# A change to a kernel

A Trainium2 kernel in raw Bass for eight cores. Each change is traced through the code before it is run; then its result is given, and at the end why.

## The inputs

From the reference program:

~~~python
kernel_name = 'mk_prb_d1_jaxref_1024_f3efc2'
def setup_inputs(seed: int = 0):
    np.random.seed(seed)
    _w = jnp.asarray
    def _L0_attn_setup():
        import jax, jax.numpy as jnp
        import numpy as np
        NUM_HEADS = 16
        DIM = 1024
        HARMONICS = 32
        B, L = (2, 2048)
        def holo_linear(x, basis, phase, amp):
            resonance = jnp.einsum('bli,hi->blh', x, basis)
            w = amp * jnp.cos(phase)
            return jnp.einsum('blh,oh->blo', resonance, w)
        key = jax.random.key(seed)
        ks = jax.random.split(key, 13)
        two_pi = 2.0 * np.pi
        def make_proj(k0, k1):
            basis = jax.random.normal(k0, (HARMONICS, DIM), dtype=jnp.float32)
            basis = basis / jnp.linalg.norm(basis, axis=1, keepdims=True)
            phase = jax.random.normal(k1, (DIM, HARMONICS), dtype=jnp.float32) * two_pi
            amp = jnp.ones((DIM, HARMONICS), dtype=jnp.float32) / HARMONICS
            return (basis, phase, amp)
        x = jax.random.normal(ks[0], (B, L, DIM), dtype=jnp.float32)
        bq, pq, aq = make_proj(ks[1], ks[2])
        bk, pk, ak = make_proj(ks[3], ks[4])
        bv, pv, av = make_proj(ks[5], ks[6])
        bo, po, ao = make_proj(ks[7], ks[8])
        return {'x': x, 'basis_q': bq, 'phase_q': pq, 'amp_q': aq, 'basis_k': bk, 'phase_k': pk, 'amp_k': ak, 'basis_v': bv, 'phase_v': pv, 'amp_v': av, 'basis_o': bo, 'phase_o': po, 'amp_o': ao}
    _L0_attn_in = _L0_attn_setup()
    def _L0_ffn_setup():
        import jax, jax.numpy as jnp
        import numpy as np
        B, S, D = (1, 2048, 1024)
        E, K, F = (8, 2, 1408)
        NS = 2
        SCALE = 2.5
        def _swiglu_mlp(x, wg, wu, wd):
            return jax.nn.silu(x @ wg) * (x @ wu) @ wd
        key = jax.random.key(seed)
        ks = jax.random.split(key, 8)
        s = 0.02
        return {'hidden_states': jax.random.normal(ks[0], (B, S, D), jnp.float32), 'gate_w': jax.random.normal(ks[1], (E, D), jnp.float32) * s, 'w_gate': jax.random.normal(ks[2], (E, D, F), jnp.float32) * s, 'w_up': jax.random.normal(ks[3], (E, D, F), jnp.float32) * s, 'w_down': jax.random.normal(ks[4], (E, F, D), jnp.float32) * s, 'sw_gate': jax.random.normal(ks[5], (D, F * NS), jnp.float32) * s, 'sw_up': jax.random.normal(ks[6], (D, F * NS), jnp.float32) * s, 'sw_down': jax.random.normal(ks[7], (F * NS, D), jnp.float32) * s}
    _L0_ffn_in = _L0_ffn_setup()
    _d = {
        "L0_attn_x": _L0_attn_in["x"],
        "L0_attn_basis_q": _L0_attn_in["basis_q"],
        "L0_attn_phase_q": _L0_attn_in["phase_q"],
        "L0_attn_amp_q": _L0_attn_in["amp_q"],
        "L0_attn_basis_k": _L0_attn_in["basis_k"],
        "L0_attn_phase_k": _L0_attn_in["phase_k"],
        "L0_attn_amp_k": _L0_attn_in["amp_k"],
        "L0_attn_basis_v": _L0_attn_in["basis_v"],
        "L0_attn_phase_v": _L0_attn_in["phase_v"],
        "L0_attn_amp_v": _L0_attn_in["amp_v"],
        "L0_attn_basis_o": _L0_attn_in["basis_o"],
        "L0_attn_phase_o": _L0_attn_in["phase_o"],
        "L0_attn_amp_o": _L0_attn_in["amp_o"],
        "L0_ffn_gate_w": _L0_ffn_in["gate_w"],
        "L0_ffn_w_gate": _L0_ffn_in["w_gate"],
        "L0_ffn_w_up": _L0_ffn_in["w_up"],
        "L0_ffn_w_down": _L0_ffn_in["w_down"],
        "L0_ffn_sw_gate": _L0_ffn_in["sw_gate"],
        "L0_ffn_sw_up": _L0_ffn_in["sw_up"],
        "L0_ffn_sw_down": _L0_ffn_in["sw_down"],
    }
    _x0 = _d["L0_attn_x"]
    _d["L0_attn_x"] = jax.random.normal(jax.random.fold_in(jax.random.key(seed), 1), (8, 2048, 1024), dtype=_x0.dtype)
    del _x0
    return _d
~~~

## The kernel

This version passes the check below. Parts that the changes do not touch are left out, as marked.

~~~python
import numpy as np
from contextlib import ExitStack
import concourse.bass as bass
import concourse.mybir as mybir
from concourse.bass_utils import run_bass_kernel_spmd
F32 = mybir.dt.float32
BF16 = mybir.dt.bfloat16
I32 = mybir.dt.int32
U32 = mybir.dt.uint32
AF = mybir.ActivationFunctionType
ALU = mybir.AluOpType
AX = mybir.AxisListType.X
T = 2048
D = 1024
NC8 = 8
NT = 16
NTG = 4
HARM = 32
E = 8
FE = 1408
NFM = 11
# ... lines 22 to 28 left out
MAIN_T = 8
OV = 4
# ... lines 31 to 36 stand in the diff
PX_STEP = 24
OH_STEP = 40
def tiles_of(u):
    return MAIN_T if u < E else OV_T
def tile0(u):
    return u * MAIN_T if u < E else E * MAIN_T + (u - E) * OV_T
# ... lines 43 to 48 left out
    for k, it in enumerate(items):
        into[first + (k * (last - first)) // n].append(it)
def fill_plan():
    plan = [[] for _ in range(NSTEP + 1)]
    def gu(half):
# ... lines 54 to 58 left out
    def down(tg):
# ... lines 60 to 81 left out
        self.at = {}
# ... lines 83 to 89 left out
    def up(self, *event):
        self.n += 1
        if event:
            self.marks.at[(self.name,) + event] = self.n
        return self.n
def build_once(M):
# ... lines 96 to 101 left out
    amp = {p: nc.dram_tensor(f"amp_{p}", [D, HARM], F32, kind="ExternalInput")
           for p in "qkvo"}
    gate_w_h = nc.dram_tensor("gate_w", [E, D], F32, kind="ExternalInput")
    w_gate_h = nc.dram_tensor("w_gate", [E, D, FE], F32, kind="ExternalInput")
    w_up_h = nc.dram_tensor("w_up", [E, D, FE], F32, kind="ExternalInput")
    w_down_h = nc.dram_tensor("w_down", [E, FE, D], F32, kind="ExternalInput")
    sw_gate_h = nc.dram_tensor("sw_gate", [D, 2 * FE], F32, kind="ExternalInput")
    sw_up_h = nc.dram_tensor("sw_up", [D, 2 * FE], F32, kind="ExternalInput")
# ... lines 110 to 115 stand in the diff
    K0 = 204800
    ident_bf = at("ident_bf", [128, 128], BF16, K0)
    ident_f = at("ident_f", [128, 128], F32, K0 + 256)
    wTo = at("wTo", [128, D], BF16, K0 + 768)
    Cpad = at("Cpad", [128, 4 * 128], BF16, K0 + 2816)
    rv = at("rv", [128, NT * HARM], BF16, K0 + 3840)
    ones32 = at("ones32", [128, 32], BF16, K0 + 4864)
    bias = at("bias", [128, 1], F32, K0 + 4928)
    lg_all = at("lg_all", [128, 128], F32, K0 + 4960)
    idxG = at("idxG", [128, NTILE], I32, K0 + 5472)
# ... lines 126 to 139 stand in the diff
    Pt = [at(f"Pt{b}", [128, 1024], BF16, 176128 + 2048 * b) for b in range(4)]
    resO = at("resO", [128, T], BF16, 184320)
# ... lines 142 to 184 left out
    Q2 = Q1 + 64 * len(c16)
    i16 = [at(f"i16_{k}", [128, 16], I32, Q2 + 64 * k) for k in range(2)]
    Q3 = Q2 + 128
    wbf = [at(f"wbf{k}", [128, 16], BF16, Q3 + 32 * k) for k in range(6)]
    Q4 = Q3 + 192
    e8 = ("n", "ov", "vo", "bo", "t", "e", "e8")
    E8 = {n: at("e_" + n, [128, 8], F32, Q4 + 32 * k) for k, n in enumerate(e8)}
    Q5 = Q4 + 32 * len(e8)
    v32 = ("ind", "t", "u", "vi")
    V32 = {n: at("v_" + n, [128, OV * E], F32, Q5 + 128 * k) for k, n in enumerate(v32)}
    Q6 = Q5 + 128 * len(v32)
    v4 = ("any", "ev", "mv", "t")
    V4 = {n: at("v4_" + n, [128, OV], F32, Q6 + 32 * k) for k, n in enumerate(v4)}
# ... lines 198 to 205 stand in the diff
    tq2 = at("tq2", [128, NTILE], F32, Q7 + 1184)
    iotaT = at("iotaT", [128, NTILE], F32, Q7 + 1504)
    Q8 = Q7 + 1824
    mb = at("mb", [128, 128], BF16, Q8)
    low = at("low", [128, 128], BF16, Q8 + 256)
    ones128 = at("ones128", [128, 128], BF16, Q8 + 512)
# ... lines 212 to 228 stand in the diff
    q_lg = s0.enter_context(nc.psum_tensor("q_lg", [128, 512], F32))
    q_rq = s0.enter_context(nc.psum_tensor("q_rq", [128, 512], F32))
# ... lines 231 to 242 left out
    dn_bank = (p_dn, p_gu[2], p_gu[1], p_gu[0], p_dn, p_gu[2], p_dn, p_gu[2])
# ... lines 244 to 247 left out
    before = {}
    held = [None, None]
    for s, it in flat:
        b = bank_of(it)
        before[it] = held[b]
# ... lines 253 to 261 left out
    with ExitStack() as st_sem:
        def sem(name):
            return st_sem.enter_context(nc.semaphore(name))
        pe_done = sem("pe_done")
        vec_done = sem("vec_done")
        act_done = sem("act_done")
        pool_done = sem("pool_done")
        phases_in = sem("phases_in")
        basis_in = sem("basis_in")
        x_in = [sem(f"x_in{b}") for b in range(4)]
        xn_sent = [sem(f"xn_sent{b}") for b in range(2)]
        gu_in = [sem(f"gu_in{b}") for b in range(3)]
        dw_in = sem("dw_in")
# ... lines 275 to 283 stand in the diff
                    e.wait_ge(act_done, M["act", "hi", i - 4])
                    e.wait_ge(pool_done, M["pool", "xf", i - 4])
                e.dma_start(x_t[i % 4][:, :], x_h[i * 128:(i + 1) * 128, :]
                            ).then_inc(x_in[i % 4], 16)
                if i >= 3:
                    j = i - 3
                    e.wait_ge(act_done, M["act", "hi", j])
                    e.dma_start(xn_h[j * 128:(j + 1) * 128, :], hi_t[j % 2][:, :]
                                ).then_inc(xn_sent[j % 2], 16)
            for j in range(NT - 3, NT):
                e.wait_ge(act_done, M["act", "hi", j])
                e.dma_start(xn_h[j * 128:(j + 1) * 128, :], hi_t[j % 2][:, :]
                            ).then_inc(xn_sent[j % 2], 16)
            for i in range(2):
                e.dma_start(xo[i][:, :], x_h[i * 128:(i + 1) * 128, :]).then_inc(xo_in[i], 16)
            for i in range(NT):
                b = i % 2
                e.wait_ge(vec_done, M["vec", "evac", ("D", i, 1, 2)])
                e.dma_start(out_h[i * 128:(i + 1) * 128, :], xo[b][:, :]
                            ).then_inc(out_sent[b], 16)
                if i + 2 < NT:
# ... lines 305 to 320 stand in the diff
            for k, p in enumerate("qkvo"):
# ... lines 322 to 331 left out
            for i in range(NT):
                b = i % 2
                g.wait_ge(vec_done, M["vec", "stat", i])
                if i >= 2:
                    g.wait_ge(pool_done, M["pool", "lo", i - 2])
                C.up("xf", i)
                g.tensor_scalar(xf_t[b][:, :], x_t[i % 4][:, :], rs_t[b][:, :], nm_t[b][:, :],
                                ALU.mult, ALU.add).then_inc(pool_done, 1)
                g.wait_ge(pool_done, C.n)
# ... lines 341 to 344 left out
                g.tensor_tensor(lo_t[b][:, :], xf_t[b][:, :], hi_t[b][:, :], ALU.subtract
                                ).then_inc(pool_done, 1)
# ... lines 347 to 350 left out
            for name, tile, pat, mult, first in (
                    ("idxB", v3(R_["idxB"]), [[0, 16], [1, 8]], 0, int(BIG)),
                    ("iotaR", R_["iotaR"][:, :], [[1, 128]], 0, 0),
                    ("iotaP", iotaP[:, :], [[0, 1]], 1, 0),
                    ("lop1", lop1[:, :], [[0, 1]], 1, 1),
                    ("e", E8["e"][:, :], [[1, 8]], 0, 0),
# ... lines 357 to 364 stand in the diff
                     [[0, OV], [128, OV_T]], 0, 0)):
                C.up("route_consts")
                g.iota(tile, pat, base=first, channel_multiplier=mult,
                       allow_small_or_imprecise_dtypes=True).then_inc(pool_done, 1)
            for k in range(3, 2 * NGRP):
                kk = k - 3
                half, c = kk // NGRP, (kk % NGRP) * 2 + 1
                g.wait_ge(pe_done, M["pe", "item", ("U", c, 2 * half + 1)])
                load_group(k)
                if k == 8:
                    g.wait_ge(vec_done, M["vec", "tables"])
                    g.wait_ge(pe_done, M["pe", "item", ("OH", NT - 1)])
                    for q in range(2):
                        g.dma_start(
                            Dw[:, q * 11 * D:(q + 1) * 11 * D].rearrange("p (c d) -> p c d", c=11),
                            sw_down_h[q * FE:(q + 1) * FE, :].rearrange("(c p) d -> p c d", p=128)
                        ).then_inc(dw_in, 16)
            def load_gu(u):
                b = u % 2
                if u < E:
                    for w, h in ((wG, w_gate_h), (wU, w_up_h)):
# ... lines 386 to 446 stand in the diff
                for t in range(tiles_of(u)):
# ... lines 448 to 459 stand in the diff
                if C.n:
                    v.wait_ge(vec_done, C.n)
            v.wait_ge(pool_done, M["pool", "iota2d"])
# ... lines 463 to 468 left out
            C.up()
            v.memset(ones32[:], 1.0).then_inc(vec_done, 1)
            C.up()
            v.memset(wTo[:], 0.0).then_inc(vec_done, 1)
            C.up()
            v.memset(epsln[:], EPS_LN).then_inc(vec_done, 1)
            C.up("const")
            v.memset(Cpad[:], 0.0).then_inc(vec_done, 1)
# ... lines 477 to 650 left out
            def routing():
# ... lines 652 to 775 left out
                v.tensor_single_scalar(E8["ov"][:], E8["n"][:], 1024.0, ALU.is_gt
                                       ).then_inc(vec_done, 1)
# ... lines 778 to 782 left out
                v.tensor_tensor(E8["ov"][:], E8["ov"][:], E8["t"][:], ALU.add).then_inc(vec_done, 1)
# ... lines 784 to 789 left out
                    v.tensor_tensor(E8["vo"][:, e_:e_ + 1], E8["vo"][:, e_ - 1:e_],
                                    E8["ov"][:, e_ - 1:e_], ALU.add).then_inc(vec_done, 1)
                own()
                C.up()
                v.tensor_scalar(E8["bo"][:], E8["vo"][:], float(OV_T), float(E * MAIN_T - MAIN_T),
                                ALU.mult, ALU.add).then_inc(vec_done, 1)
# ... lines 796 to 805 left out
                    v.tensor_tensor(v3(wk), v3(mk), e3(E8["e8"]), ALU.mult).then_inc(vec_done, 1)
# ... lines 807 to 811 left out
                    v.tensor_tensor(v3(wk), v3(mk), e3(E8["bo"]), ALU.mult).then_inc(vec_done, 1)
# ... lines 813 to 845 left out
                for i in range(NT):
                    for k in range(2):
                        b_, s_, w_ = ("b1", "s1", "w1") if k == 0 else ("b2", "s2", "w2")
                        o = (2 * i + k) % 4
                        if i >= 2:
                            v.wait_ge(pe_done, M["pe", "item", ("OH", i - 2)])
# ... lines 852 to 858 left out
                        for q, val in enumerate(vals):
                            C.up("onehot", i)
                            v.tensor_scalar(V[o][:, q * NTILE:(q + 1) * NTILE],
                                            R_["iotaR"][:, 0:NTILE], c[s_][:, i:i + 1], val,
                                            ALU.is_equal, ALU.mult).then_inc(vec_done, 1)
                    if i:
                        v.wait_ge(pe_done, M["pe", "item", ("OH", i - 1)])
# ... lines 866 to 873 left out
                v.wait_ge(pe_done, M["pe", "item", ("OH", NT - 1)])
# ... lines 875 to 884 left out
                v.tensor_single_scalar(tq[:], accT[:, N:2 * N], 0.5, ALU.is_lt).then_inc(vec_done, 1)
# ... lines 886 to 895 left out
                v.scalar_tensor_tensor(tq2[:], tq[:], SKIP, tf[:], ALU.mult, ALU.add
                                       ).then_inc(vec_done, 1)
                own()
                C.up()
                v.tensor_scalar(tq[:], tq[:], iotaP[:, :], 0.0, ALU.mult, ALU.add
                                ).then_inc(vec_done, 1)
                own()
                C.up()
                v.tensor_copy(idxG[:], tq2[:]).then_inc(vec_done, 1)
                own()
                C.up()
                v.tensor_single_scalar(tq2[:], accT[:, N:2 * N], 0.5, ALU.is_lt
# ... lines 908 to 915 left out
                v.tensor_tensor(tf[:], tf[:], tq[:], ALU.add).then_inc(vec_done, 1)
# ... lines 917 to 938 left out
                vv = {n: V32[n].ap().rearrange("p (v e) -> p v e", e=8) for n in V32}
                def over_v(t_):
                    return bass.AP(t_, 0, [[8, 128], [0, OV], [1, 8]])
# ... lines 942 to 947 left out
                v.tensor_single_scalar(V32["ind"][:], V32["u"][:], 0.0, ALU.is_ge
                                       ).then_inc(vec_done, 1)
                C.up()
                v.tensor_tensor(vv["t"], vv["u"], over_v(E8["ov"]), ALU.is_lt).then_inc(vec_done, 1)
                own()
                C.up()
                v.tensor_tensor(V32["ind"][:], V32["ind"][:], V32["t"][:], ALU.mult
                                ).then_inc(vec_done, 1)
                own()
                C.up()
                v.tensor_reduce(V4["any"][:], vv["ind"], AX, ALU.add).then_inc(vec_done, 1)
                C.up()
                v.tensor_tensor(vv["t"], vv["ind"], over_v(E8["e"]), ALU.mult).then_inc(vec_done, 1)
                own()
                C.up()
                v.tensor_reduce(V4["ev"][:], vv["t"], AX, ALU.add).then_inc(vec_done, 1)
                C.up()
                v.tensor_scalar(V32["u"][:], V32["u"][:], -512.0, -1024.0, ALU.mult, ALU.add
# ... lines 966 to 969 left out
                v.tensor_tensor(vv["u"], vv["u"], over_v(E8["n"]), ALU.add).then_inc(vec_done, 1)
# ... lines 971 to 980 left out
                v.tensor_reduce(V4["mv"][:], vv["u"], AX, ALU.add).then_inc(vec_done, 1)
# ... lines 982 to 995 left out
                v.tensor_scalar(tq[:], tq[:], 511.0, 1.0, ALU.mult, ALU.add).then_inc(vec_done, 1)
                own()
                C.up()
                v.tensor_copy(ntil[:], tq[:]).then_inc(vec_done, 1)
                yield
                C.up()
                v.tensor_scalar(V4["any"][:], V4["any"][:], -SKIP, SKIP, ALU.mult, ALU.add
                                ).then_inc(vec_done, 1)
                own()
# ... lines 1005 to 1027 stand in the diff
                v.wait_ge(pe_done, M["pe", "item", it])
                if it[0] == "G":
# ... lines 1030 to 1033 left out
                    v.scalar_tensor_tensor(silu_t[:], tanh_t[:], 1.0, p_f[0][:, :], ALU.add,
                                           ALU.mult).then_inc(vec_done, 1)
                elif it[0] == "U":
                    _, c, tg = it
                    own()
                    if c == 0 and tg < 2:
                        for b in range(2):
                            v.wait_ge(xn_sent[b], 16 * NT // 2)
                        v.wait_ge(pool_done, M["pool", "lo", NT - 1])
                        v.wait_ge(act_done, M["act", "xnT", NT - 1])
                    if c == 0 and tg >= 2:
                        v.wait_ge(pe_done, M["pe", "item", ("D", (tg - 2) * 4 + 3, 1, 2)])
                    C.up("evac", it)
                    v.scalar_tensor_tensor(hS[tg % 2][:, c * 512:(c + 1) * 512], silu_t[:], 0.5,
                                           p_f[1][:, :], ALU.mult, ALU.mult).then_inc(vec_done, 1)
# ... lines 1049 to 1060 left out
            def head_group(q):
                gq = q % 4
                v.wait_ge(pe_done, M["pe", "pv", q * 16 + 15])
                if gq == 0 and q:
                    v.wait_ge(pe_done, M["pe", "item", ("R", q // 4 - 1)])
# ... lines 1066 to 1069 left out
                v.tensor_copy(U[:, gq * 512:(gq + 1) * 512], p_pv[:, :]).then_inc(vec_done, 1)
# ... lines 1071 to 1075 left out
                v.tensor_tensor(U[:, gq * 512:(gq + 1) * 512], U[:, gq * 512:(gq + 1) * 512],
                                sum_t[:], ALU.mult).then_inc(vec_done, 1)
# ... lines 1078 to 1088 left out
            for u in range(NUNIT):
                for blk in range(blocks_of(u)):
                    for cf in range(NFM):
                        k = blk * NFM + cf
                        v.wait_ge(act_done, M["act", "silu", u, k])
# ... lines 1094 to 1099 stand in the diff
                                        sg[k % 2][:, :], p_gu[k % 3][1], ALU.mult
                                        ).then_inc(vec_done, 1)
# ... lines 1102 to 1113 stand in the diff
            def own():
                if C.n:
                    s.wait_ge(act_done, C.n)
# ... lines 1117 to 1123 left out
            def transposed(i):
# ... lines 1125 to 1134 left out
                s.activation(loT[b][:, :], q_lo[:, :], AF.Copy).then_inc(act_done, 1)
                if i % 4 == 3:
                    tg = i // 4
                    s.wait_ge(pe_done, M["pe", "rq", tg])
# ... lines 1139 to 1153 left out
            s.wait_ge(vec_done, M["vec", "const"])
# ... lines 1155 to 1179 left out
            for st in range(NSTEP):
                for pr in range(2):
                    k = 2 * st + pr
                    s.wait_ge(pe_done, M["pe", "sc", k])
# ... lines 1184 to 1188 left out
                    if pr == 0:
                        for it in plan[st]:
                            if it[0] == "G":
                                _, c, tg = it
                                s.wait_ge(pe_done, M["pe", "item", it])
# ... lines 1194 to 1201 left out
            for u in range(NUNIT):
                for blk in range(blocks_of(u)):
                    for cf in range(NFM):
# ... lines 1205 to 1208 left out
                        elif u:
                            s.wait_ge(vec_done, M["vec", "h", u - 1,
                                                  blocks_of(u - 1) * NFM - 1])
# ... lines 1212 to 1233 stand in the diff
                         p_dn[t % 2].bitcast(BF16).rearrange(
                             "p (c t) -> p c t", c=NC8), AF.Copy).then_inc(act_done, 1)
        def tensor(t):
            C = Count(M, "pe")
            t.wait_ge(vec_done, M["vec", "const"])
# ... lines 1239 to 1254 left out
            def logits(i):
# ... lines 1256 to 1269 left out
                if i % 4 == 3:
                    tg = i // 4
                    if tg:
                        t.wait_ge(act_done, M["act", "rq", tg - 1])
# ... lines 1274 to 1355 left out
            def item(it):
                if before[it] is not None and not (it[0] == "D" and it[3]):
                    t.wait_ge(vec_done, M["vec", "evac", before[it]])
                if it[0] in ("G", "U"):
                    kind, c, tg = it
# ... lines 1361 to 1388 left out
                else:
# ... lines 1390 to 1399 left out
                    if part == 2:
                        t.wait_ge(vec_done, M["vec", "evac", ("R", tg)])
# ... lines 1402 to 1440 left out
            for it in plan[NSTEP]:
                item(it)
            M.at["pe", "merged"] = C.n
            one = t.alloc_register("one")
            t.reg_mov(one, 1)
            ncol = t.alloc_register("ncol")
# ... lines 1447 to 1457 stand in the diff
                        t.wait_ge(act_done, M["act", "y", last])
                    elif u == 1:
                        t.wait_ge(act_done, M["act", "xT", tile0(0) + tiles_of(0) - 2 + tt])
                    else:
                        for k in fill_end:
                            t.wait_ge(vec_done, M["vec", "evac", k])
                for c in range(NC8):
# ... lines 1465 to 1471 stand in the diff
            for tt in range(tiles_of(0)):
                transposes(tile0(0) + tt, 0, tt)
            for u in range(NUNIT):
                b = u % 2
                for blk in range(blocks_of(u)):
# ... lines 1477 to 1479 left out
                    for cf in range(NFM):
                        k = blk * NFM + cf
                        pb = p_gu[k % 3]
                        if k == 0:
                            t.wait_ge(wgu_in[b], 32 * (u // 2 + 1))
                            t.wait_ge(act_done, M["act", "xT", tile0(u) + tiles_of(u) - 1])
# ... lines 1486 to 1493 stand in the diff
                                mm = t.matmul(
                                    pb[m].shape_from_register(sh_blk),
                                    w[b][:, c * FE + cf * 128: c * FE + cf * 128 + 128],
                                    xTu(u)[:, x0:x0 + 512].shape_from_register(sh_blk),
# ... lines 1498 to 1508 stand in the diff
                    t.move_shape([sh_til], [[(one, ncol), (one, one), (one, one), (one, one)]])
                    blk = tt // 4
                    if tt % 4 == 0:
                        t.wait_ge(vec_done, M["vec", "h", u, blk * NFM + NFM - 1])
                    if tt == 0:
                        if u + 1 < NUNIT:
                            t.wait_ge(act_done, M["act", "xT",
                                                  tile0(u + 1) + tiles_of(u + 1) - 1])
                    for d in range(2):
                        if tt >= 4:
                            prev = a - 4 if tt < 6 else a - 2
                            t.wait_ge(vec_done, M["vec", "y", prev]) if d == 0 else \
                                t.wait_ge(act_done, M["act", "y", prev])
                        elif d == 0 and tt:
                            t.wait_ge(vec_done, M["vec", "h", u, blocks_of(u) * NFM - 1])
                        for c in range(NFM):
# ... lines 1525 to 1531 stand in the diff
                        mm.then_inc(pe_done, 1)
                M.at["pe", "down", u] = C.n
# ... lines 1534 to 1572 left out
~~~

## The check

Each version is built for the chip and then run in the instruction-level simulator with its race detector on. The run must end, and the outputs must be finite and agree with the reference within bounds. A version can fail by a data race, a semaphore race, a deadlock, NaN or inf, wrong values, a read of memory that it has not written, or a refusal by the build. The simulator fills memory that was never written with NaN and refuses most reads of bytes that still belong to an earlier tile. The race detector takes semaphore waits and drains, with what follows from them, as order. Queue order serves between TensorE's matmuls and transposes, except in the row-tile case below; on another engine it does not order a compute instruction's write after an earlier compute instruction's read, whatever the distance. It also counts as data races, when nothing orders them, two engines on one PSUM bank and 32-partition quadrant, reads included; two matmuls from different row tiles of one tiling mode into one bank and quadrant; and two Pool instructions in which different Q7 cores both read or both write the same 16 partitions, the cores being counted from each operand's start partition. A wait on an engine's compute instruction covers its earlier compute instructions. Most reads of SBUF or PSUM bytes last written under another tensor's name are refused, padding included.

## Change 1, to the kernel above

~~~diff
--- before.py
+++ after.py
@@ -31,6 +31,8 @@
 OV_T = 4
 NTILE = E * MAIN_T + OV * OV_T
 NUNIT = E + OV
+XN = 8
+YN = 4
 SKIP = 1048576.0
 NSTEP = 256
 NGRP = 11
@@ -110,6 +112,7 @@
     sw_down_h = nc.dram_tensor("sw_down", [2 * FE, D], F32, kind="ExternalInput")
     out_h = nc.dram_tensor("out", [T + 128, D], F32, kind="ExternalOutput")
     xn_h = nc.dram_tensor("xn", [T, D], BF16, kind="Internal")
+    kept = [nc.dram_tensor(f"kept_{n}", [E * 128, NC8 * FE], BF16, kind="Internal") for n in "gud"]
     base = (nc.sbuf_base + 31) // 32 * 32
     def at(name, shape, dtype, offset):
         return nc.alloc_sbuf_tensor_at(name, shape, dtype, offset=base + offset)
@@ -126,14 +129,14 @@
     idxS = at("idxS", [128, NTILE], I32, K0 + 5792)
     wsl = at("wsl", [128, NTILE], F32, K0 + 6112)
     idxWG = at("idxWG", [128, OV], I32, K0 + 6432)
-    idxWD = at("idxWD", [128, OV * NFM], I32, K0 + 6464)
+    idxO = at("idxO", [128, E], I32, K0 + 6464)
     nblk = at("nblk", [128, 2 * E + OV], I32, K0 + 6656)
     ntil = at("ntil", [128, NTILE], I32, K0 + 6752)
     xnT = at("xnT", [128, NC8 * T], BF16, 0)
     gring = [at(f"gring{b}", [128, 2 * NC8 * 256], BF16, 32768 + 8192 * b) for b in range(3)]
     rk4 = at("rk4", [128, T], BF16, 57344)
-    rq = at("rq", [HARM, T], BF16, 61440)
-    U = at("U", [128, 4 * 512], BF16, 65536)
+    rq = at("rq", [HARM, T], BF16, 65536)
+    U = at("U", [128, 4 * 512], BF16, 61440)
     A = [at(f"A{qb}", [128, 4 * 512], BF16, 69632 + 4096 * qb) for qb in range(NTG)]
     hS = [at(f"hS{b}", [128, NFS * 512], BF16, 86016 + 22528 * b) for b in range(2)]
     Dw = at("Dw", [128, NFS * D], BF16, 131072)
@@ -198,8 +201,6 @@
     Q7 = Q6 + 32 * len(v4)
     iotaP = at("iotaP", [128, 1], F32, Q7)
     lop1 = at("lop1", [128, 1], F32, Q7 + 32)
-    iotaC = at("iotaC", [128, OV * NFM], F32, Q7 + 64)
-    wd_f = at("wd_f", [128, OV * NFM], F32, Q7 + 256)
     nf = at("nf", [128, 2 * E + OV], F32, Q7 + 448)
     tf = at("tf", [128, NTILE], F32, Q7 + 544)
     tq = at("tq", [128, NTILE], F32, Q7 + 864)
@@ -212,17 +213,16 @@
     OHb = [at(f"OHb{k}", [128, 128], BF16, Q8 + 768 + 256 * k) for k in range(4)]
     V = [at(f"V{k}", [128, 5 * NTILE], BF16, Q8 + 1792 + 800 * k) for k in range(4)]
     accT = at("accT", [128, 5 * NTILE], F32, Q8 + 4992)
-    wG = [at(f"wG{b}", [128, NC8 * FE], BF16, 67584 * b) for b in range(2)]
-    wU = [at(f"wU{b}", [128, NC8 * FE], BF16, 67584 * b + 22528) for b in range(2)]
-    wD = [at(f"wD{b}", [128, NFM * D], BF16, 67584 * b + 45056) for b in range(2)]
-    xT0 = at("xT0", [128, NC8 * 1024], BF16, 69632)
-    xT1 = [at(f"xT1{b}", [128, NC8 * 1024], BF16, 135168 + 16384 * b) for b in range(2)]
-    hT = at("hT", [128, NFM * 1024], BF16, 167936)
-    xg = [at(f"xg{b}", [128, D], BF16, 190464 + 2048 * b) for b in range(2)]
-    y = [at(f"y{b}", [128, D], F32, 194560 + 4096 * b) for b in range(2)]
-    sg = [at(f"sg{b}", [128, 512], BF16, 202752 + 1024 * b) for b in range(2)]
+    wG = [at(f"wG{b}", [128, NC8 * FE], BF16, 81920 * b) for b in range(2)]
+    wU = [at(f"wU{b}", [128, NC8 * FE], BF16, 81920 * b + 22528) for b in range(2)]
+    y = [at(f"y{b}", [128, D], F32, 45056 + 4096 * b) for b in range(YN)]
+    sg = [at(f"sg{b}", [128, 512], BF16, 61440 + 1024 * b) for b in range(2)]
+    xg = at("xg", [128, XN * D], BF16, 65536)
+    wD = at("wD", [128, NFM * D], BF16, 126976)
+    xT = [at(f"xT{b}", [128, NC8 * 1024], BF16, 149504 + 16384 * b) for b in range(2)]
+    hT = at("hT", [128, NFM * 1024], BF16, 182272)
     def xTu(u):
-        return xT0 if u == 0 else xT1[u % 2]
+        return xT[u % 2]
     s0 = ExitStack()
     q_hi = [s0.enter_context(nc.psum_tensor(f"q_hi{b}", [128, 1024], BF16)) for b in range(2)]
     q_lo = s0.enter_context(nc.psum_tensor("q_lo", [128, 1024], BF16))
@@ -275,9 +275,11 @@
         xo_in = [sem(f"xo_in{b}") for b in range(2)]
         out_sent = [sem(f"out_sent{b}") for b in range(2)]
         wgu_in = [sem(f"wgu_in{b}") for b in range(2)]
-        wd_in = [sem(f"wd_in{b}") for b in range(2)]
-        xg_in = [sem(f"xg_in{b}") for b in range(2)]
-        y_sent = [sem(f"y_sent{b}") for b in range(2)]
+        wd_in = sem("wd_in")
+        gu_kept = [sem(f"gu_kept{b}") for b in range(2)]
+        d_kept = sem("d_kept")
+        xg_in = [sem(f"xg_in{b}") for b in range(XN)]
+        y_sent = [sem(f"y_sent{b}") for b in range(YN)]
         def sync(e):
             for i in range(NT):
                 if i >= 4:
@@ -305,16 +307,14 @@
                     e.wait_ge(out_sent[b], 16 * (i // 2 + 1))
                     e.dma_start(xo[b][:, :], x_h[(i + 2) * 128:(i + 3) * 128, :]
                                 ).then_inc(xo_in[b], 16)
-            for b in range(2):
-                e.wait_ge(y_sent[b], 16 * NTILE // 2)
+            for b in range(YN):
+                e.wait_ge(y_sent[b], 16 * NTILE // YN)
         def gpsimd(g):
             C = Count(M, "pool")
             last_row = g.alloc_register("last_row")
             g.reg_mov(last_row, T - 1)
             last_gu = g.alloc_register("last_gu")
             g.reg_mov(last_gu, E * 128 - 1)
-            last_d = g.alloc_register("last_d")
-            g.reg_mov(last_d, E * FE - 1)
             C.up("iota2d")
             g.iota(iota2d[:, :], [[1, 128]], channel_multiplier=-1,
                    allow_small_or_imprecise_dtypes=True).then_inc(pool_done, 1)
@@ -357,8 +357,6 @@
                     ("e8", E8["e8"][:, :], [[MAIN_T, 8]], 0, 0),
                     ("vi", V32["vi"].ap().rearrange("p (v e) -> p v e", e=8), [[1, OV], [0, 8]],
                      0, 0),
-                    ("iotaC", iotaC.ap().rearrange("p (v c) -> p v c", c=NFM),
-                     [[0, OV], [128, NFM]], 1, 0),
                     ("iotaT", iotaT[:, 0:E * MAIN_T].rearrange("p (e t) -> p e t", t=MAIN_T),
                      [[0, E], [128, MAIN_T]], 0, 0),
                     ("iotaT2", iotaT[:, E * MAIN_T:NTILE].rearrange("p (e t) -> p e t", t=OV_T),
@@ -386,61 +384,74 @@
                         g.dma_start(w[b][:, :], h[u].rearrange("(p c) f -> p (c f)", c=NC8)
                                     ).then_inc(wgu_in[b], 16)
                 else:
-                    for w, h in ((wG, w_gate_h), (wU, w_up_h)):
+                    for w, h in ((wG, kept[0]), (wU, kept[1])):
                         g.indirect_dma_start(
-                            w[b][:, :], None,
-                            h.ap().rearrange("e (p c) f -> (e p) (c f)", c=NC8),
+                            w[b][:, :], None, h[:, :],
                             bass.IndirectOffsetOnAxis(ap=idxWG[:, u - E:u - E + 1].bitcast(U32),
                                                       axis=0),
                             bounds_check=last_gu, oob_is_err=False).then_inc(wgu_in[b], 16)
             def load_d(u):
+                if u < E:
+                    g.dma_start(wD[:, :].rearrange("p (c d) -> p c d", c=NFM),
+                                w_down_h[u].rearrange("(c p) d -> p c d", p=128)
+                                ).then_inc(wd_in, 16)
+                else:
+                    g.indirect_dma_start(
+                        wD[:, :], None, kept[2][:, :],
+                        bass.IndirectOffsetOnAxis(ap=idxWG[:, u - E:u - E + 1].bitcast(U32),
+                                                  axis=0),
+                        bounds_check=last_gu, oob_is_err=False).then_inc(wd_in, 16)
+            def keep(u):
                 b = u % 2
-                if u < E:
-                    g.dma_start(wD[b][:, :].rearrange("p (c d) -> p c d", c=NFM),
-                                w_down_h[u].rearrange("(c p) d -> p c d", p=128)
-                                ).then_inc(wd_in[b], 16)
-                else:
-                    for c in range(NFM):
-                        k = (u - E) * NFM + c
-                        g.indirect_dma_start(
-                            wD[b][:, c * D:(c + 1) * D], None,
-                            w_down_h.ap().rearrange("e f d -> (e f) d"),
-                            bass.IndirectOffsetOnAxis(ap=idxWD[:, k:k + 1].bitcast(U32), axis=0),
-                            bounds_check=last_d, oob_is_err=False).then_inc(wd_in[b], 16)
-            def gather(a):
-                if a >= 2:
-                    g.wait_ge(pe_done, M["pe", "xT", a - 2])
-                g.indirect_dma_start(
-                    xg[a % 2][:, :], None, xn_h[:, :],
-                    bass.IndirectOffsetOnAxis(ap=idxG[:, a:a + 1].bitcast(U32), axis=0),
-                    bounds_check=last_row, oob_is_err=False).then_inc(xg_in[a % 2], 16)
+                where = bass.IndirectOffsetOnAxis(ap=idxO[:, u:u + 1].bitcast(U32), axis=0)
+                g.wait_ge(wgu_in[b], 32 * (u // 2 + 1))
+                for w, h in ((wG, kept[0]), (wU, kept[1])):
+                    g.indirect_dma_start(h[:, :], where, w[b][:, :], None,
+                                         bounds_check=last_gu, oob_is_err=False
+                                         ).then_inc(gu_kept[b], 16)
+                g.wait_ge(wd_in, 16 * (u + 1))
+                g.indirect_dma_start(kept[2][:, :], where, wD[:, :], None,
+                                     bounds_check=last_gu, oob_is_err=False).then_inc(d_kept, 16)
+            def gathers(u):
+                for t in range(tiles_of(u)):
+                    a = tile0(u) + t
+                    if a >= XN:
+                        g.wait_ge(pe_done, M["pe", "xT", a - XN])
+                    g.indirect_dma_start(
+                        xg[:, (a % XN) * D:(a % XN + 1) * D], None, xn_h[:, :],
+                        bass.IndirectOffsetOnAxis(ap=idxG[:, a:a + 1].bitcast(U32), axis=0),
+                        bounds_check=last_row, oob_is_err=False).then_inc(xg_in[a % XN], 16)
+            g.wait_ge(pe_done, M["pe", "sc", 2 * 191 + 1])
+            C.up("xg_clear")
+            g.memset(xg[:, :], 0.0).then_inc(pool_done, 1)
+            g.wait_ge(pool_done, M["pool", "xg_clear"])
+            g.wait_ge(xn_sent[0], 16 * NT // 2)
+            g.wait_ge(xn_sent[1], 16 * NT // 2)
+            gathers(0)
             g.wait_ge(pe_done, M["pe", "item", ("U", NFS - 1, 3)])
             load_gu(0)
-            g.wait_ge(vec_done, M["vec", "U", 15])
-            g.wait_ge(pe_done, M["pe", "item", ("R", 3)])
-            for b in range(2):
-                C.up("xg_clear", b)
-                g.memset(xg[b][:, :], 0.0).then_inc(pool_done, 1)
-            load_d(0)
-            g.wait_ge(pool_done, M["pool", "xg_clear", 1])
-            g.wait_ge(xn_sent[0], 16 * NT // 2)
-            g.wait_ge(xn_sent[1], 16 * NT // 2)
-            for t in range(tiles_of(0)):
-                gather(tile0(0) + t)
+            gathers(1)
+            g.wait_ge(pe_done, M["pe", "merged"])
             for u in range(NUNIT):
+                if u:
+                    g.wait_ge(pe_done, M["pe", "down", u - 1])
+                    if u < E + 1:
+                        g.wait_ge(d_kept, 16 * u)
+                load_d(u)
                 if u + 1 < NUNIT:
-                    if u == 0:
-                        g.wait_ge(pe_done, M["pe", "merged"])
-                    else:
+                    if u:
                         g.wait_ge(pe_done, M["pe", "gu", u - 1])
-                        load_gu(u + 1)
-                        g.wait_ge(pe_done, M["pe", "down", u - 1])
-                    load_d(u + 1)
-                    for t in range(tiles_of(u + 1)):
-                        gather(tile0(u + 1) + t)
-                    if u == 0:
-                        g.wait_ge(pe_done, M["pe", "gu", 0])
-                        load_gu(1)
+                        if u < E + 1:
+                            g.wait_ge(gu_kept[(u - 1) % 2], 32 * ((u - 1) // 2 + 1))
+                    if u == E - 1:
+                        keep(u)
+                        g.wait_ge(gu_kept[0], 32 * E // 2)
+                        g.wait_ge(gu_kept[1], 32 * E // 2)
+                    load_gu(u + 1)
+                if u + 2 < NUNIT:
+                    gathers(u + 2)
+                if u < E - 1:
+                    keep(u)
                 if u == 0:
                     g.wait_ge(out_sent[0], 16 * NT // 2)
                     g.wait_ge(out_sent[1], 16 * NT // 2)
@@ -448,12 +459,13 @@
                     a = tile0(u) + t
                     g.wait_ge(vec_done, M["vec", "y", a])
                     g.wait_ge(act_done, M["act", "y", a])
-                    if a:
-                        g.wait_ge(y_sent[(a - 1) % 2], 16 * ((a - 1) // 2 + 1))
+                    if t == 0 and u:
+                        for b in range(YN):
+                            g.wait_ge(y_sent[b], 16 * tile0(u) // YN)
                     g.indirect_dma_start(
                         out_h[:, :],
                         bass.IndirectOffsetOnAxis(ap=idxS[:, a:a + 1].bitcast(U32), axis=0),
-                        y[a % 2][:, :], None, compute_op=ALU.add).then_inc(y_sent[a % 2], 16)
+                        y[a % YN][:, :], None, compute_op=ALU.add).then_inc(y_sent[a % YN], 16)
         def vector(v):
             C = Count(M, "vec")
             def own():
@@ -1005,23 +1017,25 @@
                 C.up()
                 v.scalar_tensor_tensor(V4["t"][:], V4["ev"][:], 128.0, V4["any"][:], ALU.mult,
                                        ALU.add).then_inc(vec_done, 1)
-                C.up()
-                v.scalar_tensor_tensor(V4["ev"][:], V4["ev"][:], float(FE), V4["any"][:], ALU.mult,
-                                       ALU.add).then_inc(vec_done, 1)
                 own()
                 C.up()
                 v.tensor_single_scalar(V4["t"][:], V4["t"][:], iotaP[:, :], ALU.add
                                        ).then_inc(vec_done, 1)
                 C.up()
-                v.tensor_tensor(wd_f.ap().rearrange("p (v c) -> p v c", c=NFM),
-                                iotaC.ap().rearrange("p (v c) -> p v c", c=NFM),
-                                bass.AP(V4["ev"], 0, [[OV, 128], [1, OV], [0, NFM]]), ALU.add
-                                ).then_inc(vec_done, 1)
-                own()
+                v.tensor_single_scalar(E8["t"][:], E8["ov"][:], 0.5, ALU.is_lt
+                                       ).then_inc(vec_done, 1)
+                C.up()
+                v.tensor_scalar(E8["vo"][:], E8["e"][:], 128.0, iotaP[:, :], ALU.mult, ALU.add
+                                ).then_inc(vec_done, 1)
+                own()
+                C.up()
+                v.scalar_tensor_tensor(E8["t"][:], E8["t"][:], SKIP, E8["vo"][:], ALU.mult, ALU.add
+                                       ).then_inc(vec_done, 1)
                 C.up()
                 v.tensor_copy(idxWG[:], V4["t"][:]).then_inc(vec_done, 1)
+                own()
                 C.up("tables")
-                v.tensor_copy(idxWD[:], wd_f[:]).then_inc(vec_done, 1)
+                v.tensor_copy(idxO[:], E8["t"][:]).then_inc(vec_done, 1)
             def evac(it):
                 if it[0] in ("PX", "OH"):
                     return
@@ -1094,6 +1108,9 @@
                         v.wait_ge(pe_done, M["pe", "up", u, k])
                         if k == 0:
                             v.wait_ge(pe_done, M["pe", "down", u - 1] if u else M["pe", "merged"])
+                            if u == 0:
+                                for b in range(2):
+                                    v.wait_ge(out_sent[b], 16 * NT // 2)
                         own()
                         C.up("h", u, k)
                         v.tensor_tensor(hT[:, cf * 1024 + blk * 512: cf * 1024 + blk * 512 + 512],
@@ -1102,12 +1119,10 @@
                 for t in range(tiles_of(u)):
                     a = tile0(u) + t
                     v.wait_ge(pe_done, M["pe", "dn", a, 0])
-                    if a >= 2:
-                        v.wait_ge(y_sent[a % 2], 16 * (a // 2))
-                    else:
-                        v.wait_ge(out_sent[a], 16 * NT // 2)
+                    if a >= YN:
+                        v.wait_ge(y_sent[a % YN], 16 * (a // YN))
                     C.up("y", a)
-                    v.tensor_single_scalar(y[a % 2][:, 0:512], dn_bank[t][0],
+                    v.tensor_single_scalar(y[a % YN][:, 0:512], dn_bank[t][0],
                                            wsl[:, a:a + 1], ALU.mult).then_inc(vec_done, 1)
         def scalar(s):
             C = Count(M, "act")
@@ -1212,22 +1227,20 @@
                         C.up("silu", u, k)
                         s.activation(sg[k % 2][:, :], p_gu[k % 3][0], AF.Silu
                                      ).then_inc(act_done, 1)
-                        if blk == 0 and u + 1 < NUNIT and 2 <= cf and cf - 2 < tiles_of(u + 1):
-                            rows_T(s, C, u + 1, cf - 2)
+                        if blk == 0 and u + 1 < NUNIT and 3 <= cf and cf - 3 < tiles_of(u + 1):
+                            rows_T(s, C, u + 1, cf - 3)
                 for t in range(tiles_of(u)):
                     a = tile0(u) + t
                     s.wait_ge(pe_done, M["pe", "dn", a, 1])
-                    if a >= 2:
-                        s.wait_ge(y_sent[a % 2], 16 * (a // 2))
-                    else:
-                        s.wait_ge(out_sent[a], 16 * NT // 2)
+                    if a >= YN:
+                        s.wait_ge(y_sent[a % YN], 16 * (a // YN))
                     C.up("y", a)
-                    s.activation(y[a % 2][:, 512:1024], dn_bank[t][1], AF.Copy,
+                    s.activation(y[a % YN][:, 512:1024], dn_bank[t][1], AF.Copy,
                                  scale=wsl[:, a:a + 1]).then_inc(act_done, 1)
         def rows_T(s, C, u, t):
             a = tile0(u) + t
             s.wait_ge(pe_done, M["pe", "xT", a])
-            if t == 0 and u >= 3:
+            if t == 0 and u >= 2:
                 s.wait_ge(pe_done, M["pe", "gu", u - 2])
             C.up("xT", a)
             s.activation(xTu(u).ap().rearrange("p (c t) -> p c t", c=NC8)[:, :, t * 128:(t + 1) * 128],
@@ -1447,11 +1460,10 @@
             sh_blk = t.shape_register(0)
             sh_til = t.shape_register(1)
             def transposes(a, u, tt):
-                t.wait_ge(xg_in[a % 2], 16 * (a // 2 + 1))
+                t.wait_ge(xg_in[a % XN], 16 * (a // XN + 1))
                 if tt >= 2:
                     t.wait_ge(act_done, M["act", "xT", a - 2])
                 else:
-                    prev = tile0(u - 1) - tiles_of(u - 2) if u >= 2 else -1
                     if u >= 2:
                         last = tile0(u - 2) + tiles_of(u - 2) - 1
                         t.wait_ge(vec_done, M["vec", "y", last])
@@ -1465,7 +1477,7 @@
                     mm = t.transpose(
                         p_dn[tt % 2].bitcast(BF16)[
                             :, c * 128:(c + 1) * 128],
-                        xg[a % 2][:, :].rearrange("p (j c) -> p c j", c=NC8)[:, c, :],
+                        xg[:, (a % XN) * D:(a % XN + 1) * D].rearrange("p (j c) -> p c j", c=NC8)[:, c, :],
                         ident_bf[:])
                 C.up("xT", a)
                 mm.then_inc(pe_done, 1)
@@ -1486,8 +1498,9 @@
                         if k >= 3:
                             t.wait_ge(vec_done, M["vec", "h", u, k - 3])
                         elif u:
-                            t.wait_ge(vec_done, M["vec", "y", tile0(u - 1) + tiles_of(u - 1) - 1])
-                            t.wait_ge(act_done, M["act", "y", tile0(u - 1) + tiles_of(u - 1) - 1])
+                            a = tile0(u - 1) + (3, 2, 7 if u <= E else 1)[k]
+                            t.wait_ge(vec_done, M["vec", "y", a])
+                            t.wait_ge(act_done, M["act", "y", a])
                         for m, w in enumerate((wG, wU)):
                             for c in range(NC8):
                                 x0 = c * 1024 + blk * 512
@@ -1498,11 +1511,10 @@
                                     start=(c == 0), stop=(c == NC8 - 1))
                             C.up("gate" if m == 0 else "up", u, k)
                             mm.then_inc(pe_done, 1)
-                        if blk == 0 and u + 1 < NUNIT and 2 <= cf and cf - 2 < tiles_of(u + 1):
-                            transposes(tile0(u + 1) + cf - 2, u + 1, cf - 2)
+                        if blk == 0 and u + 1 < NUNIT and 3 <= cf and cf - 3 < tiles_of(u + 1):
+                            transposes(tile0(u + 1) + cf - 3, u + 1, cf - 3)
                 M.at["pe", "gu", u] = C.n
-                t.wait_ge(wd_in[b], 16 * (u // 2 + 1) if u < E
-                          else 16 * (E // 2 + NFM * ((u - E) // 2 + 1)))
+                t.wait_ge(wd_in, 16 * (u + 1))
                 for tt in range(tiles_of(u)):
                     a = tile0(u) + tt
                     t.reg_load(ncol, ntil[0:1, a:a + 1])
@@ -1525,7 +1537,7 @@
                             mm = t.matmul(
                                 dn_bank[tt][d].shape_from_register(sh_til),
                                 hT[:, c * 1024 + tt * 128: c * 1024 + tt * 128 + 128],
-                                wD[b][:, c * D + d * 512: c * D + d * 512 + 512
+                                wD[:, c * D + d * 512: c * D + d * 512 + 512
                                       ].shape_from_register(sh_til),
                                 start=(c == 0), stop=(c == NFM - 1))
                         C.up("dn", a, d)
~~~

### Trace

1. Hunks in order:
   - XN=8 and YN=4 are added.
   - DRAM `kept` g/u/d appears, bf16 [1024, 11264].
   - `idxWD` becomes `idxO` [128,8].
   - `rq` and `U` swap addresses.
   - `iotaC` and `wd_f` go.
   - SBUF is re-laid: wG/wU, 4 y, sg, 8-slot xg, single wD, two xT, hT.
   - Semaphores: single `wd_in`, `gu_kept`, `d_kept`, 8 `xg_in`, 4 `y_sent`.
   - The sync tail waits over YN.
   - Pool gets kept-table loads, `keep`, `gathers`, a new main loop, and a scatter wait moved under `t == 0 and u`.
   - Routing computes `idxO`.
   - Vector's h waits for out_sent at u=0; y uses `a % YN`.
   - ACT and PE start next-unit transposes at cf 3.
   - The PE gate waits on tiles (3, 2, 7 or 1).
   - `wd_in` counts to 16*(u+1).

2. Address map. wG0 is 0..22528, wU0 to 45056, y 45056..61440, sg 61440..63488, xg 65536..81920, wG1 81920..104448, wU1 to 126976, wD to 149504, xT0 to 165888, xT1 to 182272, hT to 204800 = K0. These do not overlap each other. In the constants, idxO ends at K0+6496, below nblk at 6656.

3. Does xg's early clear hit live data? It covers rq (65536..69632) and A[0..2] (69632..81920). A[3] starts at 81920 and U now ends at 65536. Pool waits for `M["pe", "sc", 2 * 191 + 1]`; 256 steps over four query blocks give 64 each, so step 191 ends block 2. The readers of rq are left out; the printed wait fits. Pool then waits its own memset before gathering.

4. The other overlays follow PE work. load_gu(0) waits for `("U", NFS - 1, 3)`, the last reader of gring and xnT there. load_d(0) and load_gu(1) come after `merged`, which covers hS, Dw and A[3]. sg over U is written after gate(0), later than merged on PE. hT waits for merged and, at u=0, for both out_sent at 128. The overlays close on these waits, as far as the printed addresses go.

5. `idxO` arithmetic: t = (ov<0.5), vo = 128e+p, t = t*SKIP+vo. The largest value, 1048576+1023, is exact in fp32. The write of `E8["vo"]` follows an own() after its last printed reader (line 942 region, partly left out). own() stands before the in-place op and before the idxO copy; idxO carries "tables". Pool waited for tables at k==8. An expert with overflow is kept at rows 128e+p, and `idxWG` = 128*ev+p+skip matches. The row width is 8*1408 = 11*1024 = 11264, so wD rows fit too.

6. Kept ordering. load_gu(u+1) overwrites slot (u-1)%2 after `gu` of u-1 and gu_kept at 32*((u-1)//2+1). At u=1 that is gu_kept[0] at 32; at u=4, gu_kept[1] at 64; at u=8, gu_kept[1] at 128. At u=7, keep(7) is issued, then both reach 128 before load_gu(8). load_d(u) waits for d_kept 16u up to u=8 (128), ahead of the first read of kept[2]. Successive keeps on one table are also serial, because keep(u+1) follows the wait on keep(u). Each increment of wd_in follows the waits for the previous count, since `down` of u-1 lies behind it.

7. Can Pool and PE lock? gathers(1) waits for xT 0..7, which PE does before gate(0) and which need only gathers(0). gathers(2) waits for xT 8..15, made in unit 0's block 0 at cf 3..10; nothing there needs a scatter. In the middle, at u=4, gathers(6) waits for unit 5's transposes in PE unit 4; these need y of unit 3, whose scatters Pool issued in iteration 3. At u=9, gathers(11) (a=76..79) waits for xT 68..71, long done. No cycle appears.

8. PSUM. dn_bank puts tile 3 on gu0, tile 2 on gu1, tiles 1, 5, 7 on gu2. Gate k=0, 1, 2 waits for tiles 3, 2, 7, or 1 after a four-tile unit; u<=E selects units whose predecessor has eight. vec and act are both waited. p_dn for unit 11's tile 0 was last read at unit 10's tile 0; the k=0 wait on tile 3 covers it. xT slot reuse waits for `gu` of u-2. These close.

9. Scatter. The old line was `if a: g.wait_ge(y_sent[(a - 1) % 2], 16 * ((a - 1) // 2 + 1))`, so each accumulating scatter into out_h waited for its predecessor. The new wait runs only at `t == 0 and u`, with 16*tile0(u)//4: at u=1 that is 32 on each of four semaphores, exactly tiles 0..7. Inside unit 0, the scatter of a=1 follows vec and act y 1 only. Neither implies y_sent[0], because slot 1 is first used without a y_sent wait. So scatters 0 and 1 are both in flight into out_h with `compute_op=ALU.add`. For a=4, y waits for y_sent[0] at 16, but not for scatters 1..3.

10. Do the rows differ? Real tokens of one expert are distinct. Empty slots are not: out_h has T+128 rows, the scatter has no bounds check, and the idxS computation multiplies the empty flag by `iotaP`, giving an offset by partition only (lines 908 to 915 are left out). With 2048 tokens, two choices and eight experts, a mean expert fills four of eight tiles, so tiles 5 to 7 are largely or wholly empty. Their scatters would then name the same 128 spare rows. Scatter 6 needs y 6, which waits for y_sent[2] of tile 2 only; scatter 5 is not waited for. Overlap in rows therefore goes with missing order, and an access taken as the whole tensor overlaps from tiles 0 and 1 already.

11. Does the queue order them? The Trainium skill's DMA page says two DMAs through one queue are not ordered in their writes, and that any accumulating DMA beside another access of the same bytes must wait for the earlier one's semaphore. Nothing printed supplies that wait within a unit. Spare rows gain zero-weight data, so returned values could survive, but the pair stays an unordered read-modify-write in DRAM.

12. Weighing: layout, kept tables, PSUM waits and queue cycles close on their lines. The one open place is step 9, met at unit 0's second scatter or at the first pair of partly empty tiles. Doubt remains over the left-out idxS lines and over how indirect rows are tracked. The forecast is a data race on out_h between two accumulating scatters.

Verdict before the run: it fails with a data race (chance of passing: 27 in 100).

### Result

The version failed with a data race.

~~~text
RaceCondition: Single-core race (core 0)
READ(out) without proper synchronization with prior op WRITE(out) that updates y_sent3 to 16, but this READ only waited on y_sent3 >= 0. Both are SDMA packets (numbered per (queue, engine) ring, over the whole run, in the order their producers registered them): prior is packet #86 on SWDGE queue 0 (qPoolDynamic) engine 15; current is packet #87 on SWDGE queue 0 (qPoolDynamic) engine 15: same ring (engine 15), but no packet from #86 up to (not including) #87 carries DMB, and a bit on the later packet itself orders nothing before it. Remedy: DMB on the earlier packet (or one between them) if the [cut]
Prior Instruction I-483 :  PL DMACopy out=[dt.float32@out_set:[[1024, 2176], [1, 1024]]] in=[dt.float32@y3_204_set:[[1024, 128], [1, 1024]], dt.uint32@idxS_52_set+3:[[80, 128], [1, 1]], R[Pool_last_index]] queue=qPoolDynamic mode=Copy oob_is_err=True cce_op=AluOpType.add single_packet=False ant_dge_precooked=False  update:S[y_sent3]+=16
Current Instruction I-487 :  PL DMACopy out=[dt.float32@out_set:[[1024, 2176], [1, 1024]]] in=[dt.float32@y0_201_set:[[1024, 128], [1, 1024]], dt.uint32@idxS_52_set+4:[[80, 128], [1, 1]], R[Pool_last_index]] queue=qPoolDynamic mode=Copy oob_is_err=True cce_op=AluOpType.add single_packet=False ant_dge_precooked=False  update:S[y_sent0]+=16
~~~

## Why change 1 failed

Another version passed the same check. Against the failing version (the hunks that bear on the fault; 11 others are left out):

~~~diff
--- before.py
+++ after.py
@@ -110,9 +110,9 @@
     sw_gate_h = nc.dram_tensor("sw_gate", [D, 2 * FE], F32, kind="ExternalInput")
     sw_up_h = nc.dram_tensor("sw_up", [D, 2 * FE], F32, kind="ExternalInput")
     sw_down_h = nc.dram_tensor("sw_down", [2 * FE, D], F32, kind="ExternalInput")
-    out_h = nc.dram_tensor("out", [T + 128, D], F32, kind="ExternalOutput")
+    out_h = nc.dram_tensor("out", [T + MAIN_T * 128, D], F32, kind="ExternalOutput")
     xn_h = nc.dram_tensor("xn", [T, D], BF16, kind="Internal")
-    kept = [nc.dram_tensor(f"kept_{n}", [E * 128, NC8 * FE], BF16, kind="Internal") for n in "gud"]
+    kept = [nc.dram_tensor(f"kept_{n}", [OV * 128, NC8 * FE], BF16, kind="Internal") for n in "gud"]
     base = (nc.sbuf_base + 31) // 32 * 32
     def at(name, shape, dtype, offset):
         return nc.alloc_sbuf_tensor_at(name, shape, dtype, offset=base + offset)
@@ -909,8 +919,8 @@
                                        ).then_inc(vec_done, 1)
                 own()
                 C.up()
-                v.tensor_scalar(tq[:], tq[:], iotaP[:, :], 0.0, ALU.mult, ALU.add
-                                ).then_inc(vec_done, 1)
+                v.scalar_tensor_tensor(tq[:], iotaT[:], iotaP[:, :], tq[:], ALU.add, ALU.mult
+                                       ).then_inc(vec_done, 1)
                 own()
                 C.up()
                 v.tensor_copy(idxG[:], tq2[:]).then_inc(vec_done, 1)
~~~

The accumulating scatters into `out_h` lost their ordering. The passing kernel had `g.wait_ge(y_sent[(a - 1) % 2], ...)` before every scatter after the first. The change waits only under `if t == 0 and u`, so inside a unit nothing orders a scatter after the three just before it; only the reuse of a y slot orders it after the scatter four back.

The message pairs I-483 (`y3`, `idxS+3`: tile 3) with I-487 (`y0`, `idxS+4`: tile 4). Tile 4's y reuses slot 0 and waits for `y_sent[0]` at 16, never for `y_sent[3]`; the message says `y_sent3 >= 0`. Tiles 3 and 4 likely meet in the spare rows: empty slots get `tq * iotaP`, an offset by partition alone, so both tiles name the same rows of the 128 after T.

The printed hunks of the repair add no wait. It forms `(iotaT + iotaP) * tq` and grows `out_h` to `T + MAIN_T * 128`, so tile t owns spare rows T+128t to T+128t+127. Rows within a unit become disjoint, and the unit-boundary wait covers reuse: a cure.

The rule is in the message and the Trainium skill's DMA page: accumulates on the same bytes need the earlier semaphore, and a shared ring does not order them. A chip could lose an addition, but likely only in padding with zero weight; the deciding `wsl` lines and the host's use of those rows are left out. Not run.

The trace in hindsight. The forecast was right. Step 9 decided it by finding the removed wait, and step 10 supplied the shared spare rows. Step 12 left two places open, and its second, the first pair of partly empty tiles, fits the report: the pair is tiles 3 and 4, the fifth scatter meeting the fourth, not tile 1 at unit 0's second scatter. Step 10 looked for the shared rows only in tiles 5 to 7, too late by this pair. Its "the scatter has no bounds check" is true of the call's arguments only: the message shows `R[Pool_last_index]` and `oob_is_err=True`, though the spare rows lie inside `out` and are not dropped. The pair also settles the open doubt on tracking: scatters 0 to 2 were just as unordered and were not reported, so the whole-tensor overlap in step 10 does not apply. The recounted addresses, semaphore values and bank order in steps 2, 6 and 8 hold. Steps 3, 5, 10 and 11 rested partly on left-out lines: the readers of `rq`, earlier uses of `vo`, the rest of the `idxS` computation and the zero weights.

To carry over. When a change drops the wait between accumulating indirect scatters, check that the indices of all scatters then in flight are disjoint, the padding rows of empty slots included.
